# A change to a kernel

A Trainium2 kernel in raw Bass. Each change is traced through the code before it is run; then its result is given, and at the end why.

## The inputs

From the reference program:

~~~python
kernel_name = 'mk_seq_preln_d1_jaxref_r8_60cff7'
_drawn_inputs = setup_inputs
def setup_inputs(seed: int=0):
    np.random.seed(seed)
    _w = jnp.asarray
    def _L0_attn_setup():
        import jax, jax.numpy as jnp
        import numpy as np
        D_MODEL, D_STATE, BATCH, SEQ_LEN = (128, 64, 4, 512)
        key = jax.random.key(seed)
        k1, k2, k3, k4 = jax.random.split(key, 4)
        x = jax.random.normal(k1, (BATCH, SEQ_LEN, D_MODEL), dtype=jnp.float32)
        A = jax.random.normal(k2, (D_STATE, D_STATE), dtype=jnp.float32) * 0.01
        B = jax.random.normal(k3, (D_STATE, D_MODEL), dtype=jnp.float32) * 0.01
        C = jax.random.normal(k4, (D_MODEL, D_STATE), dtype=jnp.float32) * 0.01
        D = jnp.ones((D_MODEL,), dtype=jnp.float32)
        return {'x': x, 'A': A, 'B': B, 'C': C, 'D': D}
    _L0_attn_in = _L0_attn_setup()
    def _L0_ffn_setup():
        import jax, jax.numpy as jnp
        import numpy as np
        B, S, H, F, E = (1, 256, 128, 256, 8)
        def _swiglu(x, wg, wu, wd):
            return jax.nn.silu(x @ wg.T) * (x @ wu.T) @ wd.T
        key = jax.random.key(seed)
        ks = jax.random.split(key, 8)
        sc = 1.0 / np.sqrt(H)
        scf = 1.0 / np.sqrt(F)
        return {'hidden_states': jax.random.normal(ks[0], (B, S, H), jnp.float32), 'gate_w': jax.random.normal(ks[1], (E, H), jnp.float32) * sc, 'shared_gate': jax.random.normal(ks[2], (F, H), jnp.float32) * sc, 'shared_up': jax.random.normal(ks[3], (F, H), jnp.float32) * sc, 'shared_down': jax.random.normal(ks[4], (H, F), jnp.float32) * scf, 'r_gate': jax.random.normal(ks[5], (E, F, H), jnp.float32) * sc, 'r_up': jax.random.normal(ks[6], (E, F, H), jnp.float32) * sc, 'r_down': jax.random.normal(ks[7], (E, H, F), jnp.float32) * scf}
    _L0_ffn_in = _L0_ffn_setup()
    _d = {'L0_attn_x': _L0_attn_in['x'], 'L0_attn_A': _L0_attn_in['A'], 'L0_attn_B': _L0_attn_in['B'], 'L0_attn_C': _L0_attn_in['C'], 'L0_attn_D': _L0_attn_in['D'], 'L0_ffn_gate_w': _L0_ffn_in['gate_w'], 'L0_ffn_shared_gate': _L0_ffn_in['shared_gate'], 'L0_ffn_shared_up': _L0_ffn_in['shared_up'], 'L0_ffn_shared_down': _L0_ffn_in['shared_down'], 'L0_ffn_r_gate': _L0_ffn_in['r_gate'], 'L0_ffn_r_up': _L0_ffn_in['r_up'], 'L0_ffn_r_down': _L0_ffn_in['r_down']}
    _x0 = _d['L0_attn_x']
    _d['L0_attn_x'] = jax.random.normal(jax.random.fold_in(jax.random.key(seed), 1), (16, 512, 128), dtype=_x0.dtype)
    del _x0
    return _d
def setup_inputs(seed=0):
    import zlib
    import numpy as np
    out = dict(_drawn_inputs(seed))
    spreads = {'L0_attn_D': (1.0, 0.2)}
    factors = {'L0_attn_A': 35.827, 'L0_attn_B': 4.788, 'L0_attn_C': 4.686}
    for name, (base, spread) in spreads.items():
        noise = np.random.default_rng([zlib.crc32(name.encode()), seed]).standard_normal(out[name].shape)
        drawn = base * np.exp(spread * noise) if base else spread * noise
        out[name] = jnp.asarray(drawn.astype(out[name].dtype))
    for name, factor in factors.items():
        out[name] = (out[name] * factor).astype(out[name].dtype)
    return out
~~~

## The kernel

This version passes the check below. Parts that the changes do not touch are left out, as marked.

~~~python
from contextlib import ExitStack
import numpy as np
import concourse.bass as bass
from concourse import mybir
P = 128
F32 = mybir.dt.float32
F16 = mybir.dt.float16
I32 = mybir.dt.int32
ALU = mybir.AluOpType
ACT = mybir.ActivationFunctionType
AX = mybir.AxisListType.X
SH = 2
SLOTS = P * SH
ROW = 136
PITCH = 66
REGION = PITCH * P
BIG_EXPONENT = 0x7F800000
LN_EPS = 1e-5
X_SCALE = 256.0
W_SCALE = 1024.0
H_SCALE = 0.25
XRING = 12
XTRING = 4
HRING = 4
ROUTE = 5
EARLY = 12
GROUP = 2
def columns(widths):
    out, c0 = {}, 0
    for name, width in widths:
        out[name] = slice(c0, c0 + width)
        c0 += width
    return out, c0
def const_layout(E, GT, TILES):
    return columns((("identity", P), ("b_w", P // 2), ("c_w", P), ("a_col", 1), ("d_col", 1), ("router", E),
                    ("numbers", E), ("segment", E * (GT + 1)), ("region", E), ("ones_e", E),
                    ("tile_no", TILES)))
def after(engine, semaphore, count):
    if count > 0:
        engine.wait_ge(semaphore, count)
def block_kernel(nc, x, weights, consts, tri_ones, token_ids, pads, out):
    BATCH, SEQ, D = x.shape
    N = D // 2
    F = 2 * D
    EW = weights.shape[2] // F
    E = EW - 1
    FC = F // P
    T = BATCH * SEQ
    NT = T // P
    BT = SEQ // P
    PT = 2 * BT
    PAIRS = BATCH // 2
    BLOCKS = BATCH
    TILES = NT // SH + E - 1
    assert D == P and FC == 2 and SEQ == 512 and REGION % SLOTS == 0
    GT = GROUP * PT
    GROUPS = PAIRS // GROUP
    LAST = PAIRS - 1
    col, CW = const_layout(E, GT, TILES)
    table = nc.dram_tensor("table", (E * REGION + E * SLOTS, ROW), F32, kind="Internal").ap()
    table_tiles = table.rearrange("(n p s) r -> n p s r", p=P, s=SH)
    with ExitStack() as ctx:
        def sb(name, shape, dtype=F32):
            return ctx.enter_context(nc.sbuf_tensor(name, shape, dtype))
        def sem(name):
            return ctx.enter_context(nc.semaphore(name))
        x1 = sb("x1", [P, NT, D])
        rows = sb("rows", [P, NT, ROW])
        n2T_hi = sb("n2T_hi", [P, T], F16)
        n2T_lo = sb("n2T_lo", [P, T], F16)
        w_split = sb("w_split", [P, 3, EW, 2, F], F16)
        w_full = sb("w_full", [P, 3, EW * F])
        w_line = w_full[:].rearrange("p k f -> p (k f)")
# ... lines 74 to 76 left out
        ids = sb("ids", [P, NT], I32)
# ... lines 78 to 88 left out
        l_scale = sb("l_scale", [P, 1])
# ... lines 90 to 92 left out
        o_scale = sb("o_scale", [P, 3])
# ... lines 94 to 105 left out
        nb2 = [sb(f"nb2_{k}", [P, PT]) for k in range(2)]
# ... lines 107 to 109 left out
        before = [sb(f"before{k}", [P, E, GT + 1], F16) for k in range(2)]
        picked = sb("picked", [P, GT, E])
        tanh = sb("tanh", [P, XRING, SH])
        score = sb("score", [P, XRING, SH])
# ... lines 114 to 127 left out
        hid_lo = [sb(f"hid_lo{k}", [P, SEQ], F16) for k in range(HRING)]
        x_ring = w_line[:, 0:XRING * SH * ROW].rearrange("p (k s r) -> p k s r", k=XRING, s=SH)
        x_in = [x_ring[:, k] for k in range(XRING)]
        result = [w_line[:, XRING * SH * ROW + SLOTS * k:XRING * SH * ROW + SLOTS * (k + 1)] for k in range(XRING)]
        xT_hi = [sb(f"xT_hi{k}", [P, SLOTS], F16) for k in range(XTRING)]
        xT_lo = [sb(f"xT_lo{k}", [P, SLOTS], F16) for k in range(XTRING)]
        bank = [ctx.enter_context(nc.psum_tensor(f"bank{k}", [P, 512], F32)) for k in range(8)]
        identity = const[:, col["identity"]]
# ... lines 136 to 147 left out
        gate_bank, up_bank, down_bank, tile_bank = (bank[0:2], bank[2:4], bank[4:6], bank[6:8])
# ... lines 149 to 163 left out
        s_rowset, s_idset, s_dummy = sem("rows_cleared"), sem("row_ids_set"), sem("dummy_rows_stored")
# ... lines 165 to 180 left out
        s_rank, s_picked, s_place = sem("ranks_ready"), sem("picked_ready"), sem("place_ready")
        s_tanh, s_score, s_scaled = sem("tile_tanh_ready"), sem("tile_score_ready"), sem("tile_scaled")
        s_scattered = [sem(f"rows_scattered{k}") for k in range(4)]
        s_count, s_map = sem("expert_counts_ready"), sem("tile_map_steps")
        s_g, s_u, s_silu, s_hid = sem("sh_gate"), sem("sh_up"), sem("sh_silu"), sem("sh_hidden")
        s_hh, s_hl, s_o, s_base = sem("sh_hidden_hi"), sem("sh_hidden_lo"), sem("sh_down"), sem("sh_base")
        s_out = sem("output_stored")
        s_xin = [sem(f"tile_loaded{k}") for k in range(XRING)]
        s_xt, s_xh, s_xl = sem("tile_transposed"), sem("tile_hi"), sem("tile_lo")
        r_g, r_u, r_silu, r_hid = sem("ro_gate"), sem("ro_up"), sem("ro_silu"), sem("ro_hidden")
        r_hh, r_hl, r_o, r_out = sem("ro_hidden_hi"), sem("ro_hidden_lo"), sem("ro_down"), sem("result_ready")
        s_stored = [sem(f"result_stored{k}") for k in range(XRING)]
        MAP = 12
        x_tiles = x.rearrange("b (t p) d -> p (b t) d", p=P)
        out_tiles = out[0:T, :].rearrange("(n p) d -> p n d", p=P)
        block = ctx.enter_context(nc.Block())
        @block.sync
        def _(sp):
            def load_x(q):
                sp.dma_start(x1[:, PT * q:PT * (q + 1), :], x_tiles[:, PT * q:PT * (q + 1), :]).then_inc(s_x[q], 16)
            load_x(0)
            sp.dma_start(const[:], consts).then_inc(s_const, 16)
            load_x(1)
            sp.dma_start(tri[:], tri_ones[:, 0:P]).then_inc(s_tri, 16)
            sp.dma_start(ones[:], tri_ones[:, P:2 * P]).then_inc(s_tri, 16)
            sp.dma_start(ids[:], token_ids).then_inc(s_ids, 16)
            for k in range(3):
                sp.dma_start(w_full[:, k, :], weights[k]).then_inc(s_w[k], 16)
            for q in range(2, PAIRS):
                load_x(q)
            sp.dma_start(table[E * REGION:, :], pads[E * SLOTS:, :]).then_inc(s_dummy, 16)
            row_reg = [nc.sync.alloc_register(f"row{k}") for k in range(2)]
            def load_tile(j):
                k = j % XRING
                after(sp, s_stored[k], 16 * SH * (j // XRING))
                nc.sync.reg_load(row_reg[j % 2], tile_rows[0:1, j:j + 1])
                row = nc.sync.snap(row_reg[j % 2], min_val=0, max_val=E * REGION // SLOTS + E - 1)
                sp.dma_start(x_in[k], table_tiles[bass.ds(row, 1)].rearrange("o p s r -> (o p) s r")).then_inc(s_xin[k], 16)
            def store_pads(e):
                nc.sync.reg_load(row_reg[e % 2], pad_place[0:1, e:e + 1])
                row = nc.sync.snap(row_reg[e % 2], min_val=0, max_val=E * REGION - SLOTS)
                sp.dma_start(table[bass.ds(row, SLOTS), :], pads[e * SLOTS:(e + 1) * SLOTS, :]).then_inc(s_padded, 16)
            sp.wait_ge(s_map, 1)
            for e in range(E):
                store_pads(e)
            sp.wait_ge(s_wlo, 3 * 2)
            sp.wait_ge(s_map, MAP)
            sp.wait_ge(s_dummy, 16)
            sp.wait_ge(s_padded, 16 * E)
            for k in range(4):
                sp.wait_ge(s_scattered[k], 16 * NT // 4)
            for j in range(TILES):
                load_tile(j)
            sp.wait_ge(s_out, 16 * BLOCKS)
        @block.tensor
        def _(pe):
            mm = nc.tensor.matmul
# ... lines 238 to 265 left out
            def transpose_n2(q, b):
                pe.wait_ge(s_n2, q * 2 + b + 1)
                after(pe, s_lo, q * 2 + b - 1)
                for t in range(BT):
                    i = q * PT + BT * b + t
                    last = nc.tensor.transpose(bank[5 + b][:, P * t:P * (t + 1)], rows[:, i, 0:D], identity)
                last.then_inc(s_t2, 1)
            def logits(g):
                if g == 0:
# ... lines 275 to 294 left out
            def counts():
                pe.wait_ge(s_picked, GROUPS)
                mm(count_bank, ones[:], before[(GROUPS - 1) % 2][:, :, GT], start=True, stop=True).then_inc(s_count, 1)
            def weight_top():
                pe.wait_ge(s_wmax, 4)
                nc.tensor.transpose(top_bank, w_max[:], identity).then_inc(s_wtop, 1)
            def weight_two():
                pe.wait_ge(s_ones, 1)
                pe.wait_ge(s_diag, 4)
                mm(two_bank, ones_f[:], w_diag[:], start=True, stop=True).then_inc(s_wtwo, 1)
            def shared_gate_up(b):
                tok = slice(b * SEQ, (b + 1) * SEQ)
                for c in range(FC):
                    f = slice(P * c, P * (c + 1))
                    for kind, banks, used, done in ((0, gate_bank, s_silu, s_g), (1, up_bank, s_hid, s_u)):
                        after(pe, used, b * FC + (c - FC + 1))
                        o = banks[c][:]
                        mm(o, w_split[:, kind, 0, 0, f], n2T_hi[:, tok], start=True, stop=False)
                        mm(o, w_split[:, kind, 0, 0, f], n2T_lo[:, tok], start=False, stop=False)
                        mm(o, w_split[:, kind, 0, 1, f], n2T_hi[:, tok], start=False, stop=True).then_inc(done, 1)
            def shared_down(b):
                par = b % 2
                pe.wait_ge(s_hl, b * FC + FC)
                after(pe, s_base, b - 1)
                for t in range(BT):
                    tok = slice(P * t, P * (t + 1))
                    o = down_bank[par][:, tok]
                    for c in range(FC):
                        f = slice(P * c, P * (c + 1))
                        hi, lo = hid_hi[2 * par + c][:, tok], hid_lo[2 * par + c][:, tok]
                        mm(o, hi, w_split[:, 2, 0, 0, f], start=(c == 0), stop=False)
                        mm(o, hi, w_split[:, 2, 0, 1, f], start=False, stop=False)
                        last = mm(o, lo, w_split[:, 2, 0, 0, f], start=False, stop=(c == FC - 1))
                last.then_inc(s_o, 1)
            def transpose_tile(j):
                pe.wait_ge(s_scaled, j + 1)
                after(pe, s_xl, j - 1)
                for s in range(SH):
                    last = nc.tensor.transpose(tile_bank[j % 2][:, P * s:P * (s + 1)], x_in[j % XRING][:, s, 0:D], identity)
                last.then_inc(s_xt, 1)
            w_flat = w_split[:].rearrange("p k e h f -> p (k e h f)")
            expert_reg = [nc.tensor.alloc_register(f"expert{k}") for k in range(3)]
            def load_expert(j):
                nc.tensor.reg_load(expert_reg[j % 3], tile_weights[0:1, j:j + 1])
# ... lines 339 to 354 left out
            def routed_down(j):
                pe.wait_ge(r_hl, j + 1)
                after(pe, r_out, j - 1)
                k = j % HRING
                e = expert(j)
                for s in range(SH):
                    o = down_bank[j % 2][:, P * s:P * (s + 1)]
                    for c in range(FC):
                        slot = slice(SLOTS * c + P * s, SLOTS * c + P * (s + 1))
                        mm(o, hid_hi[k][:, slot], w_of(2, e, 0, c), start=(c == 0), stop=False)
                        mm(o, hid_hi[k][:, slot], w_of(2, e, 1, c), start=False, stop=False)
                        last = mm(o, hid_lo[k][:, slot], w_of(2, e, 0, c), start=False, stop=(c == FC - 1))
                last.then_inc(r_o, 1)
# ... lines 368 to 388 left out
            pe.wait_ge(s_n1T, PAIRS * 2)
            pe.wait_ge(s_h, PAIRS)
            pe.wait_ge(s_x1, PAIRS * 2)
            for b in range(EARLY):
                shared_gate_up(b)
                if b == 0:
                    transpose_n2(LAST, 0)
# ... lines 396 to 404 left out
            pe.wait_ge(s_map, MAP)
            pe.wait_ge(s_wlo, 6)
            load_expert(0)
            shared_down(EARLY - 1)
            transpose_tile(0)
            transpose_tile(1)
            pe.wait_ge(s_silu, EARLY * FC)
            pe.wait_ge(s_hid, EARLY * FC)
            for j in range(TILES):
                if j + 2 < TILES:
                    transpose_tile(j + 2)
                routed_gate_up(j)
                if j == 0:
                    pe.wait_ge(s_base, EARLY)
                if j >= 2:
                    routed_down(j - 2)
                if j + 1 < TILES:
                    load_expert(j + 1)
            for b in range(EARLY, BLOCKS):
                if b == EARLY:
                    pe.wait_ge(r_silu, TILES)
                    routed_down(TILES - 2)
                    pe.wait_ge(r_hid, TILES)
                shared_gate_up(b)
                if b == EARLY:
                    routed_down(TILES - 1)
                    pe.wait_ge(r_out, TILES)
                if b > EARLY:
                    shared_down(b - 1)
            shared_down(BLOCKS - 1)
        @block.scalar
        def _(act):
            run = nc.scalar.activation
            def std1(q):
                act.wait_ge(s_mv1, q + 1)
                after(act, s_r1, 2 * (q - 1))
                run(sd1[q % 2][:], mv1[q % 2][:, :, 1], ACT.Sqrt, bias=eps1[:, 0:1]).then_inc(s_sd1, 1)
            def std2(q):
                act.wait_ge(s_mv2, q + 1)
# ... lines 444 to 453 left out
            def copy_n1T(q, b):
                act.wait_ge(s_t1, q * 2 + b + 1)
                after(act, s_y, q)
                run(n1T[b][:], bank[b][:], ACT.Copy).then_inc(s_n1T, 1)
            def norm2(q):
                act.wait_ge(s_nb2, q + 1)
                for t in range(PT):
                    i = q * PT + t
                    last = run(rows[:, i, 0:D], x1[:, i, :], ACT.Identity, bias=nb2[q % 2][:, t:t + 1],
                               scale=r2[q % 2][:, t:t + 1])
                    if t % BT == BT - 1:
                        last.then_inc(s_n2, 1)
            def split_hi(q, b):
                act.wait_ge(s_t2, q * 2 + b + 1)
                tok = slice((q * 2 + b) * SEQ, (q * 2 + b + 1) * SEQ)
                run(n2T_hi[:, tok], bank[5 + b][:], ACT.Copy).then_inc(s_hi, 1)
            def router_hi():
                act.wait_ge(s_scale, 3)
                run(router_split[:, 0, :], router_f, ACT.Copy, scale=w_mul[:, 0:1]).then_inc(s_rhi, 1)
            def weights_hi(k):
                act.wait_ge(s_scale, 3)
# ... lines 475 to 499 left out
            def shared_silu(s, c):
                act.wait_ge(s_g, s + 1)
                after(act, s_hid, s - 1)
                run(silu[c], gate_bank[c][:], ACT.Silu, scale=g_scale[:, 0:1]).then_inc(s_silu, 1)
            def shared_hi(s, c, b):
                act.wait_ge(s_hid, s + 1)
                after(act, s_o, b - 1)
                run(hid_hi[2 * (b % 2) + c][:], hid[c][:], ACT.Copy).then_inc(s_hh, 1)
            def tile_score(j):
                tiles = range(j, min(j + 2, TILES))
                of = slice(j % XRING, j % XRING + len(tiles))
                for i in tiles:
                    act.wait_ge(s_xin[i % XRING], 16 * (i // XRING + 1))
                run(tanh[:, of, :], x_ring[:, of, :, D + 1], ACT.Tanh, scale=l_scale[:, 0:1]).then_inc(s_tanh, 1)
                act.wait_ge(s_tanh, j // 2 + 1)
                after(act, s_scaled, j + len(tiles) - XRING)
                run(score[:, of, :], tanh[:, of, :], ACT.Identity, bias=half[:, 0:1], scale=0.5).then_inc(s_score, 1)
            def tile_hi(j):
                act.wait_ge(s_xt, j + 1)
                after(act, r_u, j - XTRING + 1)
                run(xT_hi[j % XTRING][:], tile_bank[j % 2][:, 0:SLOTS], ACT.Copy).then_inc(s_xh, 1)
            def routed_silu(j):
                act.wait_ge(r_g, j + 1)
                after(act, r_hid, j - 1)
                run(silu[j % 2], gate_bank[j % 2][:], ACT.Silu, scale=g_scale[:, 0:1]).then_inc(r_silu, 1)
            def routed_hi(j):
                act.wait_ge(r_hid, j + 1)
                after(act, r_o, j - HRING + 1)
                run(hid_hi[j % HRING][:], hid[j % 2][:], ACT.Copy).then_inc(r_hh, 1)
            def routed_result(j):
                k = j % XRING
                act.wait_ge(r_o, j + 1)
                after(act, s_stored[k], 16 * SH * (j // XRING))
                run(result[k], down_bank[j % 2][:, 0:SLOTS], ACT.Copy, scale=o_scale[:, 0:1]).then_inc(r_out, 1)
            for b in range(EARLY + 1):
                if b >= 1:
                    shared_hi(b * FC - 1, 1, b - 1)
                if b < EARLY:
                    shared_silu(b * FC, 0)
                    shared_silu(b * FC + 1, 1)
                if b == 0:
                    split_hi(LAST, 0)
                    split_hi(LAST, 1)
                if b < EARLY:
                    shared_hi(b * FC, 0, b)
            act.wait_ge(s_hid, EARLY * FC)
            act.wait_ge(s_o, EARLY)
            act.wait_ge(s_wlo, 6)
            tile_score(0)
            for j in range(-2, TILES + 1):
                if j % 2 == 0 and j + 4 < TILES:
                    tile_score(j + 4)
                if j + 2 < TILES:
                    tile_hi(j + 2)
                if 0 <= j - 1 < TILES:
                    routed_hi(j - 1)
                if 0 <= j < TILES:
                    routed_silu(j)
                if j >= 2:
                    routed_result(j - 2)
            act.wait_ge(r_hid, TILES)
            for b in range(EARLY, BLOCKS + 1):
                if b > EARLY:
                    shared_hi(b * FC - 1, 1, b - 1)
                if b < BLOCKS:
                    shared_silu(b * FC, 0)
                    if b == EARLY:
                        routed_result(TILES - 1)
                    shared_silu(b * FC + 1, 1)
                    if b == EARLY:
                        act.wait_ge(r_o, TILES)
                    shared_hi(b * FC, 0, b)
        @block.vector
        def _(dve):
            v = nc.vector
            def norm1_stats(q):
# ... lines 576 to 614 left out
            def norm2_scales(q):
# ... lines 616 to 618 left out
                dve.wait_ge(s_r2, 2 * q + 2)
                v.tensor_tensor(out=nb2[q % 2][:], in0=minus_mean2[q % 2], in1=r2[q % 2][:], op=ALU.mult).then_inc(s_nb2, 1)
            def split_lo(q):
                for b in range(2):
                    tok = slice((q * 2 + b) * SEQ, (q * 2 + b + 1) * SEQ)
                    dve.wait_ge(s_hi, q * 2 + b + 1)
                    v.tensor_tensor(out=n2T_lo[:, tok], in0=bank[5 + b][:], in1=n2T_hi[:, tok],
                                    op=ALU.subtract).then_inc(s_lo, 1)
            def route(g):
                step = g * ROUTE
                lg = logit_bank.rearrange("p (t e) -> p t e", t=GT)
                tops = rows[:, g * GT:(g + 1) * GT, D + 1]
                hot = one_hot[g % 2][:, :, 1:GT + 1].rearrange("p e t -> p t e")
                if g == 0:
                    dve.wait_ge(s_rowset, 1)
                dve.wait_ge(s_logit, g + 1)
                v.tensor_reduce(tops, lg, AX, ALU.max).then_inc(s_route, 1)
                dve.wait_ge(s_route, step + 1)
                v.tensor_tensor(out=is_top[:], in0=lg, in1=tops[:, :, None].to_broadcast([P, GT, E]),
                                op=ALU.is_equal).then_inc(s_route, 1)
                dve.wait_ge(s_route, step + 2)
                v.tensor_tensor(out=is_top[:], in0=numbers, in1=is_top[:], op=ALU.mult).then_inc(s_route, 1)
                dve.wait_ge(s_route, step + 3)
                v.tensor_reduce(first_top[:], is_top[:], AX, ALU.min).then_inc(s_route, 1)
                dve.wait_ge(s_route, step + 4)
                v.tensor_tensor(out=hot, in0=numbers, in1=first_top[:, :, None].to_broadcast([P, GT, E]),
                                op=ALU.is_equal).then_inc(s_route, 1)
                dve.wait_ge(s_route, step + 5)
                dve.wait_ge(s_carry, g + 1)
                v.tensor_tensor_scan(before[g % 2][:].rearrange("p e t -> p (e t)"), segment,
                                     one_hot[g % 2][:].rearrange("p e t -> p (e t)"), 0.0,
                                     ALU.mult, ALU.add).then_inc(s_before, 1)
                if g + 1 < GROUPS:
                    dve.wait_ge(s_before, g + 1)
                    v.tensor_copy(one_hot[(g + 1) % 2][:, :, 0], before[g % 2][:, :, GT]).then_inc(s_carry, 1)
            def places(g):
                dve.wait_ge(s_rank, g + 1)
                v.tensor_tensor(out=picked[:], in0=rank_bank, in1=one_hot[g % 2][:, :, 1:GT + 1].rearrange("p e t -> p t e"),
                                op=ALU.mult).then_inc(s_picked, 1)
                dve.wait_ge(s_picked, g + 1)
                with nc.allow_low_precision(reason="whole numbers below 2**17 converted on the write"):
                    v.tensor_reduce(place[:, g * GT:(g + 1) * GT], picked[:], AX, ALU.add).then_inc(s_place, 1)
# ... lines 661 to 702 left out
            def routed_weights_lo(k):
                dve.wait_ge(s_whi, 2 * k + 2)
                v.scalar_tensor_tensor(out=w_split[:, k, 1:EW, 1, :],
                                       in0=w_full[:, k, F:].rearrange("p (e f) -> p e f", e=E),
                                       scalar=w_mul[:, 1 + k:2 + k], in1=w_split[:, k, 1:EW, 0, :],
                                       op0=ALU.mult, op1=ALU.subtract).then_inc(s_wlo, 1)
# ... lines 709 to 768 left out
            def shared_hidden(s, c):
                dve.wait_ge(s_u, s + 1)
                dve.wait_ge(s_silu, s + 1)
                after(dve, s_hl, s - 1)
                v.scalar_tensor_tensor(out=hid[c][:], in0=up_bank[c][:], scalar=h_scale[:, 0:1], in1=silu[c],
                                       op0=ALU.mult, op1=ALU.mult).then_inc(s_hid, 1)
            def shared_lo(s, c, b):
                par = b % 2
                dve.wait_ge(s_hh, s + 1)
                after(dve, s_o, b - 1)
                v.tensor_tensor(out=hid_lo[2 * par + c][:], in0=hid[c][:], in1=hid_hi[2 * par + c][:],
                                op=ALU.subtract).then_inc(s_hl, 1)
            def base(b):
                own = x1[:, b * BT:(b + 1) * BT, :]
                dve.wait_ge(s_o, b + 1)
                v.scalar_tensor_tensor(out=own, in0=down_bank[b % 2][:].rearrange("p (t d) -> p t d", t=BT),
                                       scalar=o_scale[:, 0:1], in1=own, op0=ALU.mult, op1=ALU.add).then_inc(s_base, 1)
            def tile_scale(j):
                k = j % XRING
                dve.wait_ge(s_score, j // 2 + 1)
                for s in range(SH):
                    last = v.tensor_scalar(x_in[k][:, s, 0:D], x_in[k][:, s, 0:D], score[:, k, s:s + 1], None, ALU.mult)
                last.then_inc(s_scaled, 1)
            dve.wait_ge(s_scale, 5)
            places(GROUPS - 2)
            for b in range(EARLY + 1):
                if b >= 1:
                    shared_lo(b * FC - 1, 1, b - 1)
                if b < EARLY:
                    shared_hidden(b * FC, 0)
                    shared_hidden(b * FC + 1, 1)
                if b == 0:
                    split_lo(LAST)
                if b < EARLY:
                    shared_lo(b * FC, 0, b)
                if b >= 1:
                    base(b - 1)
                if b == 1:
                    route(GROUPS - 1)
                if b == 2:
                    places(GROUPS - 1)
                if b == 3:
                    tile_map()
                if b in (4, 6, 8):
                    routed_weights_lo(b // 2 - 2)
            def tile_lo(j):
                dve.wait_ge(s_xh, j + 1)
                after(dve, r_u, j - XTRING + 1)
                v.tensor_tensor(out=xT_lo[j % XTRING][:], in0=tile_bank[j % 2][:, 0:SLOTS], in1=xT_hi[j % XTRING][:],
                                op=ALU.subtract).then_inc(s_xl, 1)
            def routed_hidden(j):
                dve.wait_ge(r_u, j + 1)
                dve.wait_ge(r_silu, j + 1)
                after(dve, r_hh, j - 1)
                v.scalar_tensor_tensor(out=hid[j % 2][:], in0=up_bank[j % 2][:], scalar=h_scale[:, 0:1], in1=silu[j % 2],
                                       op0=ALU.mult, op1=ALU.mult).then_inc(r_hid, 1)
            def routed_lo(j):
                k = j % HRING
                dve.wait_ge(r_hh, j + 1)
                after(dve, r_o, j - HRING + 1)
                v.tensor_tensor(out=hid_lo[k][:], in0=hid[j % 2][:], in1=hid_hi[k][:], op=ALU.subtract).then_inc(r_hl, 1)
            dve.wait_ge(s_hh, EARLY * FC)
            dve.wait_ge(s_o, EARLY)
            tile_scale(0)
            tile_scale(1)
            for j in range(-2, TILES + 1):
                if j + 4 < TILES:
                    tile_scale(j + 4)
                if j + 2 < TILES:
                    tile_lo(j + 2)
                if 0 <= j - 1 < TILES:
                    routed_lo(j - 1)
                if 0 <= j < TILES:
                    routed_hidden(j)
            dve.wait_ge(r_hh, TILES)
            dve.wait_ge(r_hl, TILES)
            for b in range(EARLY, BLOCKS + 1):
                if b > EARLY:
                    shared_lo(b * FC - 1, 1, b - 1)
                if b < BLOCKS:
                    shared_hidden(b * FC, 0)
                    shared_hidden(b * FC + 1, 1)
                    if b == EARLY:
                        dve.wait_ge(r_o, TILES)
                    shared_lo(b * FC, 0, b)
                if b > EARLY:
                    base(b - 1)
        @block.gpsimd
        def _(pool):
            g = nc.gpsimd
            def scatter_row(i):
                pool.wait_ge(s_place, i // GT + 1)
                g.indirect_dma_start(table[:, :], bass.IndirectOffsetOnAxis(ap=place[:, i:i + 1], axis=0),
                                     rows[:, i, :], None).then_inc(s_scattered[i % 4], 16)
            g.memset(ones_f[:], 1.0).then_inc(s_ones, 1)
            g.memset(rows[:, :, D:ROW], 0.0).then_inc(s_rowset, 1)
            pool.wait_ge(s_ids, 16)
            pool.wait_ge(s_rowset, 1)
            g.tensor_copy(rows[:, :, D].bitcast(I32), ids[:]).then_inc(s_idset, 1)
            pool.wait_ge(s_idset, 1)
            for i in range(NT):
                scatter_row(i)
            def scatter_result(j):
                k = j % XRING
                pool.wait_ge(r_out, j + 1)
                for s in range(SH):
                    g.indirect_dma_start(out[:, :],
                                         bass.IndirectOffsetOnAxis(ap=x_in[k][:, s, D:D + 1].bitcast(I32), axis=0),
                                         result[k][:, P * s:P * (s + 1)], None).then_inc(s_stored[k], 16)
            def add_base(b):
                pool.wait_ge(s_base, b + 1)
                g.dma_start(out_tiles[:, b * BT:(b + 1) * BT, :], x1[:, b * BT:(b + 1) * BT, :],
                            accum_op=ALU.add).then_inc(s_out, 16)
            for j in range(TILES):
                scatter_result(j)
            for k in range(XRING):
                pool.wait_ge(s_stored[k], 16 * SH * ((TILES - 1 - k) // XRING + 1))
            for b in range(BLOCKS):
                add_base(b)
            pool.wait_ge(s_out, 16 * BLOCKS)
def kernel(L0_attn_x, L0_attn_A, L0_attn_B, L0_attn_C, L0_attn_D, L0_ffn_gate_w, L0_ffn_shared_gate,
           L0_ffn_shared_up, L0_ffn_shared_down, L0_ffn_r_gate, L0_ffn_r_up, L0_ffn_r_down):
    import concourse.bacc as bacc
    from concourse.bass_utils import run_bass_kernel_spmd
    x = np.ascontiguousarray(L0_attn_x)
    BATCH, SEQ, D = x.shape
    tokens = BATCH * SEQ
    E = L0_ffn_gate_w.shape[0]
    F = L0_ffn_shared_gate.shape[0]
    def with_shared(shared, routed):
        return np.concatenate([np.asarray(shared)[None], np.asarray(routed)], axis=0)
# ... lines 900 to 910 left out
    for name, value in (
            ("identity", np.eye(P)), ("b_w", np.asarray(L0_attn_B).T), ("c_w", np.concatenate([cT, cT], axis=0)),
            ("a_col", np.tile(np.diagonal(np.asarray(L0_attn_A)), 2)[:, None]), ("d_col", np.asarray(L0_attn_D)[:, None]),
# ... lines 914 to 917 left out
    earlier = np.triu(np.ones((P, P), np.float16), 1)
    token_ids = (np.arange(token_tiles)[None, :] * P + np.arange(P)[:, None]).astype(np.int32)
    pads = np.zeros((2 * E * 2 * P, ROW), np.float32)
    pads.view(np.int32)[:, P] = tokens + np.arange(len(pads))
    arrays = {
        "x": x,
        "weights": np.ascontiguousarray(np.stack([gate, up, down])),
# ... lines 925 to 930 left out
    args = {n: nc.dram_tensor(f"in_{n}", a.shape, mybir.dt.from_np(a.dtype), kind="ExternalInput").ap()
            for n, a in arrays.items()}
    out = nc.dram_tensor("out", (tokens + len(pads), D), F32, kind="ExternalOutput").ap()
    block_kernel(nc, **args, out=out)
    result = run_bass_kernel_spmd(nc, [{f"in_{n}": a for n, a in arrays.items()}], core_ids=[0])
    return result.results[0]["out"][:tokens].reshape(BATCH, SEQ, D)
~~~

## The check

Each version is built for the chip and then run in the instruction-level simulator with its race detector on. The run must end, and the outputs must be finite and agree with the reference within bounds. A version can fail by a data race, a semaphore race, a deadlock, NaN or inf, wrong values, a read of memory that it has not written, or a refusal by the build. The simulator fills memory that was never written with NaN and refuses most reads of bytes that still belong to an earlier tile.

## Change 1, to the kernel above

~~~diff
--- before.py
+++ after.py
@@ -11,7 +11,7 @@
 AX = mybir.AxisListType.X
 SH = 2
 SLOTS = P * SH
-ROW = 136
+ROW = 264
 PITCH = 66
 REGION = PITCH * P
 BIG_EXPONENT = 0x7F800000
@@ -23,7 +23,8 @@
 XTRING = 4
 HRING = 4
 ROUTE = 5
-EARLY = 12
+LATE = 6
+MIDDLE = 3
 GROUP = 2
 def columns(widths):
     out, c0 = {}, 0
@@ -51,6 +52,8 @@
     PT = 2 * BT
     PAIRS = BATCH // 2
     BLOCKS = BATCH
+    EARLY = BLOCKS - LATE
+    FIRST = EARLY + MIDDLE
     TILES = NT // SH + E - 1
     assert D == P and FC == 2 and SEQ == 512 and REGION % SLOTS == 0
     GT = GROUP * PT
@@ -64,8 +67,11 @@
             return ctx.enter_context(nc.sbuf_tensor(name, shape, dtype))
         def sem(name):
             return ctx.enter_context(nc.semaphore(name))
-        x1 = sb("x1", [P, NT, D])
         rows = sb("rows", [P, NT, ROW])
+        x1 = rows[:, :, 0:D]
+        n2 = rows[:, :, D:2 * D]
+        row_id = rows[:, :, 2 * D]
+        row_top = rows[:, :, 2 * D + 1]
         n2T_hi = sb("n2T_hi", [P, T], F16)
         n2T_lo = sb("n2T_lo", [P, T], F16)
         w_split = sb("w_split", [P, 3, EW, 2, F], F16)
@@ -128,7 +134,6 @@
         hid_lo = [sb(f"hid_lo{k}", [P, SEQ], F16) for k in range(HRING)]
         x_ring = w_line[:, 0:XRING * SH * ROW].rearrange("p (k s r) -> p k s r", k=XRING, s=SH)
         x_in = [x_ring[:, k] for k in range(XRING)]
-        result = [w_line[:, XRING * SH * ROW + SLOTS * k:XRING * SH * ROW + SLOTS * (k + 1)] for k in range(XRING)]
         xT_hi = [sb(f"xT_hi{k}", [P, SLOTS], F16) for k in range(XTRING)]
         xT_lo = [sb(f"xT_lo{k}", [P, SLOTS], F16) for k in range(XTRING)]
         bank = [ctx.enter_context(nc.psum_tensor(f"bank{k}", [P, 512], F32)) for k in range(8)]
@@ -184,6 +189,7 @@
         s_count, s_map = sem("expert_counts_ready"), sem("tile_map_steps")
         s_g, s_u, s_silu, s_hid = sem("sh_gate"), sem("sh_up"), sem("sh_silu"), sem("sh_hidden")
         s_hh, s_hl, s_o, s_base = sem("sh_hidden_hi"), sem("sh_hidden_lo"), sem("sh_down"), sem("sh_base")
+        s_late = sem("sh_late_ready")
         s_out = sem("output_stored")
         s_xin = [sem(f"tile_loaded{k}") for k in range(XRING)]
         s_xt, s_xh, s_xl = sem("tile_transposed"), sem("tile_hi"), sem("tile_lo")
@@ -191,6 +197,8 @@
         r_hh, r_hl, r_o, r_out = sem("ro_hidden_hi"), sem("ro_hidden_lo"), sem("ro_down"), sem("result_ready")
         s_stored = [sem(f"result_stored{k}") for k in range(XRING)]
         MAP = 12
+        def block_of(b):
+            return (b + LATE) % BLOCKS
         x_tiles = x.rearrange("b (t p) d -> p (b t) d", p=P)
         out_tiles = out[0:T, :].rearrange("(n p) d -> p n d", p=P)
         block = ctx.enter_context(nc.Block())
@@ -231,7 +239,7 @@
                 sp.wait_ge(s_scattered[k], 16 * NT // 4)
             for j in range(TILES):
                 load_tile(j)
-            sp.wait_ge(s_out, 16 * BLOCKS)
+            sp.wait_ge(s_out, 16 * LATE)
         @block.tensor
         def _(pe):
             mm = nc.tensor.matmul
@@ -268,7 +276,7 @@
                 after(pe, s_lo, q * 2 + b - 1)
                 for t in range(BT):
                     i = q * PT + BT * b + t
-                    last = nc.tensor.transpose(bank[5 + b][:, P * t:P * (t + 1)], rows[:, i, 0:D], identity)
+                    last = nc.tensor.transpose(bank[5 + b][:, P * t:P * (t + 1)], n2[:, i, :], identity)
                 last.then_inc(s_t2, 1)
             def logits(g):
                 if g == 0:
@@ -303,7 +311,7 @@
                 pe.wait_ge(s_diag, 4)
                 mm(two_bank, ones_f[:], w_diag[:], start=True, stop=True).then_inc(s_wtwo, 1)
             def shared_gate_up(b):
-                tok = slice(b * SEQ, (b + 1) * SEQ)
+                tok = slice(block_of(b) * SEQ, (block_of(b) + 1) * SEQ)
                 for c in range(FC):
                     f = slice(P * c, P * (c + 1))
                     for kind, banks, used, done in ((0, gate_bank, s_silu, s_g), (1, up_bank, s_hid, s_u)):
@@ -315,7 +323,8 @@
             def shared_down(b):
                 par = b % 2
                 pe.wait_ge(s_hl, b * FC + FC)
-                after(pe, s_base, b - 1)
+                after(pe, s_base, min(b - 1, EARLY))
+                after(pe, s_late, b - 1 - EARLY)
                 for t in range(BT):
                     tok = slice(P * t, P * (t + 1))
                     o = down_bank[par][:, tok]
@@ -330,7 +339,7 @@
                 pe.wait_ge(s_scaled, j + 1)
                 after(pe, s_xl, j - 1)
                 for s in range(SH):
-                    last = nc.tensor.transpose(tile_bank[j % 2][:, P * s:P * (s + 1)], x_in[j % XRING][:, s, 0:D], identity)
+                    last = nc.tensor.transpose(tile_bank[j % 2][:, P * s:P * (s + 1)], x_in[j % XRING][:, s, D:2 * D], identity)
                 last.then_inc(s_xt, 1)
             w_flat = w_split[:].rearrange("p k e h f -> p (k e h f)")
             expert_reg = [nc.tensor.alloc_register(f"expert{k}") for k in range(3)]
@@ -389,7 +398,7 @@
             pe.wait_ge(s_n1T, PAIRS * 2)
             pe.wait_ge(s_h, PAIRS)
             pe.wait_ge(s_x1, PAIRS * 2)
-            for b in range(EARLY):
+            for b in range(FIRST):
                 shared_gate_up(b)
                 if b == 0:
                     transpose_n2(LAST, 0)
@@ -405,31 +414,31 @@
             pe.wait_ge(s_map, MAP)
             pe.wait_ge(s_wlo, 6)
             load_expert(0)
-            shared_down(EARLY - 1)
+            shared_down(FIRST - 1)
             transpose_tile(0)
             transpose_tile(1)
-            pe.wait_ge(s_silu, EARLY * FC)
-            pe.wait_ge(s_hid, EARLY * FC)
+            pe.wait_ge(s_silu, FIRST * FC)
+            pe.wait_ge(s_hid, FIRST * FC)
             for j in range(TILES):
                 if j + 2 < TILES:
                     transpose_tile(j + 2)
                 routed_gate_up(j)
                 if j == 0:
-                    pe.wait_ge(s_base, EARLY)
+                    pe.wait_ge(s_late, MIDDLE)
                 if j >= 2:
                     routed_down(j - 2)
                 if j + 1 < TILES:
                     load_expert(j + 1)
-            for b in range(EARLY, BLOCKS):
-                if b == EARLY:
+            for b in range(FIRST, BLOCKS):
+                if b == FIRST:
                     pe.wait_ge(r_silu, TILES)
                     routed_down(TILES - 2)
                     pe.wait_ge(r_hid, TILES)
                 shared_gate_up(b)
-                if b == EARLY:
+                if b == FIRST:
                     routed_down(TILES - 1)
                     pe.wait_ge(r_out, TILES)
-                if b > EARLY:
+                if b > FIRST:
                     shared_down(b - 1)
             shared_down(BLOCKS - 1)
         @block.scalar
@@ -459,7 +468,7 @@
                 act.wait_ge(s_nb2, q + 1)
                 for t in range(PT):
                     i = q * PT + t
-                    last = run(rows[:, i, 0:D], x1[:, i, :], ACT.Identity, bias=nb2[q % 2][:, t:t + 1],
+                    last = run(n2[:, i, :], x1[:, i, :], ACT.Identity, bias=nb2[q % 2][:, t:t + 1],
                                scale=r2[q % 2][:, t:t + 1])
                     if t % BT == BT - 1:
                         last.then_inc(s_n2, 1)
@@ -505,15 +514,28 @@
                 act.wait_ge(s_hid, s + 1)
                 after(act, s_o, b - 1)
                 run(hid_hi[2 * (b % 2) + c][:], hid[c][:], ACT.Copy).then_inc(s_hh, 1)
+            def late_base(b):
+                n = block_of(b)
+                act.wait_ge(s_o, b + 1)
+                if b == EARLY:
+                    for k in range(4):
+                        act.wait_ge(s_scattered[k], 16 * LATE * BT // 4)
+                run(x1[:, n * BT:(n + 1) * BT, :], down_bank[b % 2][:].rearrange("p (t d) -> p t d", t=BT), ACT.Copy,
+                    scale=o_scale[:, 0:1]).then_inc(s_late, 1)
             def tile_score(j):
                 tiles = range(j, min(j + 2, TILES))
                 of = slice(j % XRING, j % XRING + len(tiles))
                 for i in tiles:
                     act.wait_ge(s_xin[i % XRING], 16 * (i // XRING + 1))
-                run(tanh[:, of, :], x_ring[:, of, :, D + 1], ACT.Tanh, scale=l_scale[:, 0:1]).then_inc(s_tanh, 1)
+                run(tanh[:, of, :], x_ring[:, of, :, 2 * D + 1], ACT.Tanh, scale=l_scale[:, 0:1]).then_inc(s_tanh, 1)
                 act.wait_ge(s_tanh, j // 2 + 1)
-                after(act, s_scaled, j + len(tiles) - XRING)
                 run(score[:, of, :], tanh[:, of, :], ACT.Identity, bias=half[:, 0:1], scale=0.5).then_inc(s_score, 1)
+            def tile_scale(j):
+                k = j % XRING
+                act.wait_ge(s_score, j // 2 + 1)
+                for s in range(SH):
+                    last = run(x_in[k][:, s, D:2 * D], x_in[k][:, s, D:2 * D], ACT.Copy, scale=score[:, k, s:s + 1])
+                last.then_inc(s_scaled, 1)
             def tile_hi(j):
                 act.wait_ge(s_xt, j + 1)
                 after(act, r_u, j - XTRING + 1)
@@ -526,26 +548,25 @@
                 act.wait_ge(r_hid, j + 1)
                 after(act, r_o, j - HRING + 1)
                 run(hid_hi[j % HRING][:], hid[j % 2][:], ACT.Copy).then_inc(r_hh, 1)
-            def routed_result(j):
-                k = j % XRING
-                act.wait_ge(r_o, j + 1)
-                after(act, s_stored[k], 16 * SH * (j // XRING))
-                run(result[k], down_bank[j % 2][:, 0:SLOTS], ACT.Copy, scale=o_scale[:, 0:1]).then_inc(r_out, 1)
-            for b in range(EARLY + 1):
+            for b in range(FIRST + 1):
                 if b >= 1:
                     shared_hi(b * FC - 1, 1, b - 1)
-                if b < EARLY:
+                if b < FIRST:
                     shared_silu(b * FC, 0)
                     shared_silu(b * FC + 1, 1)
                 if b == 0:
                     split_hi(LAST, 0)
                     split_hi(LAST, 1)
-                if b < EARLY:
+                if b < FIRST:
                     shared_hi(b * FC, 0, b)
-            act.wait_ge(s_hid, EARLY * FC)
-            act.wait_ge(s_o, EARLY)
+                if b > EARLY:
+                    late_base(b - 1)
+            act.wait_ge(s_hid, FIRST * FC)
+            act.wait_ge(s_o, FIRST)
             act.wait_ge(s_wlo, 6)
             tile_score(0)
+            tile_scale(0)
+            tile_scale(1)
             for j in range(-2, TILES + 1):
                 if j % 2 == 0 and j + 4 < TILES:
                     tile_score(j + 4)
@@ -553,22 +574,22 @@
                     tile_hi(j + 2)
                 if 0 <= j - 1 < TILES:
                     routed_hi(j - 1)
+                if j + 4 < TILES:
+                    tile_scale(j + 4)
                 if 0 <= j < TILES:
                     routed_silu(j)
-                if j >= 2:
-                    routed_result(j - 2)
             act.wait_ge(r_hid, TILES)
-            for b in range(EARLY, BLOCKS + 1):
-                if b > EARLY:
+            for b in range(FIRST, BLOCKS + 1):
+                if b > FIRST:
                     shared_hi(b * FC - 1, 1, b - 1)
                 if b < BLOCKS:
                     shared_silu(b * FC, 0)
-                    if b == EARLY:
-                        routed_result(TILES - 1)
                     shared_silu(b * FC + 1, 1)
-                    if b == EARLY:
+                    if b == FIRST:
                         act.wait_ge(r_o, TILES)
                     shared_hi(b * FC, 0, b)
+                if b > FIRST:
+                    late_base(b - 1)
         @block.vector
         def _(dve):
             v = nc.vector
@@ -627,7 +648,7 @@
             def route(g):
                 step = g * ROUTE
                 lg = logit_bank.rearrange("p (t e) -> p t e", t=GT)
-                tops = rows[:, g * GT:(g + 1) * GT, D + 1]
+                tops = row_top[:, g * GT:(g + 1) * GT]
                 hot = one_hot[g % 2][:, :, 1:GT + 1].rearrange("p e t -> p t e")
                 if g == 0:
                     dve.wait_ge(s_rowset, 1)
@@ -779,38 +800,33 @@
                 v.tensor_tensor(out=hid_lo[2 * par + c][:], in0=hid[c][:], in1=hid_hi[2 * par + c][:],
                                 op=ALU.subtract).then_inc(s_hl, 1)
             def base(b):
-                own = x1[:, b * BT:(b + 1) * BT, :]
+                n = block_of(b)
+                own = x1[:, n * BT:(n + 1) * BT, :]
                 dve.wait_ge(s_o, b + 1)
                 v.scalar_tensor_tensor(out=own, in0=down_bank[b % 2][:].rearrange("p (t d) -> p t d", t=BT),
                                        scalar=o_scale[:, 0:1], in1=own, op0=ALU.mult, op1=ALU.add).then_inc(s_base, 1)
-            def tile_scale(j):
-                k = j % XRING
-                dve.wait_ge(s_score, j // 2 + 1)
-                for s in range(SH):
-                    last = v.tensor_scalar(x_in[k][:, s, 0:D], x_in[k][:, s, 0:D], score[:, k, s:s + 1], None, ALU.mult)
-                last.then_inc(s_scaled, 1)
             dve.wait_ge(s_scale, 5)
             places(GROUPS - 2)
-            for b in range(EARLY + 1):
+            for b in range(FIRST + 1):
                 if b >= 1:
                     shared_lo(b * FC - 1, 1, b - 1)
-                if b < EARLY:
+                if b < FIRST:
                     shared_hidden(b * FC, 0)
                     shared_hidden(b * FC + 1, 1)
                 if b == 0:
                     split_lo(LAST)
-                if b < EARLY:
+                if b < FIRST:
                     shared_lo(b * FC, 0, b)
-                if b >= 1:
+                if 1 <= b <= EARLY:
                     base(b - 1)
                 if b == 1:
                     route(GROUPS - 1)
                 if b == 2:
                     places(GROUPS - 1)
-                if b == 3:
+                if b == 5:
                     tile_map()
-                if b in (4, 6, 8):
-                    routed_weights_lo(b // 2 - 2)
+                if b in (7, 8, 9):
+                    routed_weights_lo(b - 7)
             def tile_lo(j):
                 dve.wait_ge(s_xh, j + 1)
                 after(dve, r_u, j - XTRING + 1)
@@ -827,65 +843,76 @@
                 dve.wait_ge(r_hh, j + 1)
                 after(dve, r_o, j - HRING + 1)
                 v.tensor_tensor(out=hid_lo[k][:], in0=hid[j % 2][:], in1=hid_hi[k][:], op=ALU.subtract).then_inc(r_hl, 1)
-            dve.wait_ge(s_hh, EARLY * FC)
-            dve.wait_ge(s_o, EARLY)
-            tile_scale(0)
-            tile_scale(1)
+            def routed_result(j):
+                own = x_in[j % XRING][:, :, 0:D]
+                dve.wait_ge(r_o, j + 1)
+                v.scalar_tensor_tensor(out=own, in0=down_bank[j % 2][:, 0:SLOTS].rearrange("p (s d) -> p s d", s=SH),
+                                       scalar=o_scale[:, 0:1], in1=own, op0=ALU.mult, op1=ALU.add).then_inc(r_out, 1)
+            dve.wait_ge(s_hh, FIRST * FC)
+            dve.wait_ge(s_o, FIRST)
             for j in range(-2, TILES + 1):
-                if j + 4 < TILES:
-                    tile_scale(j + 4)
                 if j + 2 < TILES:
                     tile_lo(j + 2)
+                if j >= 2:
+                    routed_result(j - 2)
                 if 0 <= j - 1 < TILES:
                     routed_lo(j - 1)
                 if 0 <= j < TILES:
                     routed_hidden(j)
             dve.wait_ge(r_hh, TILES)
             dve.wait_ge(r_hl, TILES)
-            for b in range(EARLY, BLOCKS + 1):
-                if b > EARLY:
+            for b in range(FIRST, BLOCKS + 1):
+                if b > FIRST:
                     shared_lo(b * FC - 1, 1, b - 1)
                 if b < BLOCKS:
                     shared_hidden(b * FC, 0)
+                    if b == FIRST:
+                        routed_result(TILES - 1)
                     shared_hidden(b * FC + 1, 1)
-                    if b == EARLY:
+                    if b == FIRST:
                         dve.wait_ge(r_o, TILES)
                     shared_lo(b * FC, 0, b)
-                if b > EARLY:
-                    base(b - 1)
         @block.gpsimd
         def _(pool):
             g = nc.gpsimd
+            scattered = [0]
             def scatter_row(i):
                 pool.wait_ge(s_place, i // GT + 1)
+                k = scattered[0] % 4
+                scattered[0] += 1
                 g.indirect_dma_start(table[:, :], bass.IndirectOffsetOnAxis(ap=place[:, i:i + 1], axis=0),
-                                     rows[:, i, :], None).then_inc(s_scattered[i % 4], 16)
+                                     rows[:, i, :], None).then_inc(s_scattered[k], 16)
             g.memset(ones_f[:], 1.0).then_inc(s_ones, 1)
-            g.memset(rows[:, :, D:ROW], 0.0).then_inc(s_rowset, 1)
+            g.memset(rows[:, :, 2 * D:ROW], 0.0).then_inc(s_rowset, 1)
             pool.wait_ge(s_ids, 16)
             pool.wait_ge(s_rowset, 1)
-            g.tensor_copy(rows[:, :, D].bitcast(I32), ids[:]).then_inc(s_idset, 1)
+            g.tensor_copy(row_id.bitcast(I32), ids[:]).then_inc(s_idset, 1)
             pool.wait_ge(s_idset, 1)
-            for i in range(NT):
+            for i in range(LATE * BT):
                 scatter_row(i)
+            for b in range(EARLY):
+                pool.wait_ge(s_base, b + 1)
+                for t in range(BT):
+                    scatter_row(block_of(b) * BT + t)
             def scatter_result(j):
                 k = j % XRING
                 pool.wait_ge(r_out, j + 1)
                 for s in range(SH):
                     g.indirect_dma_start(out[:, :],
-                                         bass.IndirectOffsetOnAxis(ap=x_in[k][:, s, D:D + 1].bitcast(I32), axis=0),
-                                         result[k][:, P * s:P * (s + 1)], None).then_inc(s_stored[k], 16)
-            def add_base(b):
-                pool.wait_ge(s_base, b + 1)
-                g.dma_start(out_tiles[:, b * BT:(b + 1) * BT, :], x1[:, b * BT:(b + 1) * BT, :],
+                                         bass.IndirectOffsetOnAxis(ap=x_in[k][:, s, 2 * D:2 * D + 1].bitcast(I32), axis=0),
+                                         x_in[k][:, s, 0:D], None).then_inc(s_stored[k], 16)
+            def add_late(b):
+                n = block_of(b)
+                pool.wait_ge(s_late, b - EARLY + 1)
+                g.dma_start(out_tiles[:, n * BT:(n + 1) * BT, :], x1[:, n * BT:(n + 1) * BT, :],
                             accum_op=ALU.add).then_inc(s_out, 16)
             for j in range(TILES):
                 scatter_result(j)
             for k in range(XRING):
                 pool.wait_ge(s_stored[k], 16 * SH * ((TILES - 1 - k) // XRING + 1))
-            for b in range(BLOCKS):
-                add_base(b)
-            pool.wait_ge(s_out, 16 * BLOCKS)
+            for b in range(EARLY, BLOCKS):
+                add_late(b)
+            pool.wait_ge(s_out, 16 * LATE)
 def kernel(L0_attn_x, L0_attn_A, L0_attn_B, L0_attn_C, L0_attn_D, L0_ffn_gate_w, L0_ffn_shared_gate,
            L0_ffn_shared_up, L0_ffn_shared_down, L0_ffn_r_gate, L0_ffn_r_up, L0_ffn_r_down):
     import concourse.bacc as bacc
@@ -918,7 +945,7 @@
     earlier = np.triu(np.ones((P, P), np.float16), 1)
     token_ids = (np.arange(token_tiles)[None, :] * P + np.arange(P)[:, None]).astype(np.int32)
     pads = np.zeros((2 * E * 2 * P, ROW), np.float32)
-    pads.view(np.int32)[:, P] = tokens + np.arange(len(pads))
+    pads.view(np.int32)[:, 2 * P] = tokens + np.arange(len(pads))
     arrays = {
         "x": x,
         "weights": np.ascontiguousarray(np.stack([gate, up, down])),
~~~

### Trace

1. The diff in order.
- ROW 136 to 264; EARLY=12 becomes LATE=6, MIDDLE=3, and with BATCH=16: EARLY=10, FIRST=13.
- `x1`, `n2`, `row_id`, `row_top` become views of `rows`; `result` is removed.
- New semaphore `s_late`, new `block_of(b)=(b+6)%16`; SP waits `s_out` 96.
- PE: transposes read `n2` and `x_in[..., D:2D]`; `shared_down` waits on `s_base` and `s_late`; bounds use FIRST.
- ACT: `late_base` and `tile_scale` added, `routed_result` removed, one `s_scaled` wait dropped.
- DVE: `base` goes through `block_of`, `routed_result` is an in-place add, `tile_map` at b=5, `routed_weights_lo` at 7, 8, 9.
- Pool: 24 rows scattered first, then 40 after `s_base`; `add_late` for six blocks.
- Host: pad ids move to column 256.

2. Space. Old `x1` is 64·128·4=32768 B and old `rows` 64·136·4=34816 B, together 67584. New `rows` is 64·264·4=67584. The ring needs 12·2·264=6336 floats; `w_full` has 3·9·256=6912. Both fit, with no SBUF growth.

3. Columns. Residual 0:128, normalised row 128:256, id 256, top 257, zeros from memset of 256:264. The id copy waits on `s_rowset`, and so does `route(0)`. `x1` is loaded by `load_x`, `n2` by `norm2`. The pads supply every column, with the id at 256. All bytes have a writer.

4. Does the reordered shared work read unwritten `n2T`? Trip b=0 reads block 6, b=9 reads block 15, b=10 reads block 0. Blocks 14 and 15 are split at b=0 of ACT and DVE. PE at b=8, c=0 waits `s_silu` ≥ 15; silu 14 follows `split_hi` on ACT and itself waited for `s_hid` ≥ 13, which follows `split_lo` on DVE. Ordered. Blocks up to 13 belong to pairs before LAST, whose driver lines are left out; nothing printed contradicts their being ready.

5. Down banks. b=11 writes bank 1 after `s_base` ≥ 10, so base(9) has read it. b=12 writes bank 0 after `s_late` ≥ 1, so late_base(10) has read it. `s_late` ≥ 3 at j=0 precedes the first `routed_down`. b=14 waits `s_late` ≥ 3 and b=15 waits ≥ 4, the latter covering late_base(13) on bank 1. For b=13, `r_out` ≥ TILES covers the routed readers. Closed.

6. Arithmetic. Early blocks carry x1 plus shared output in the table row, and `routed_result` adds the routed output. Late blocks carry x1 only; `late_base` replaces x1 with the scaled shared output, and `add_late` accumulates it after every `s_stored` total. Each term counts once.

7. Tile scale on ACT. `tile_score(j)` waits for both `s_xin`, and `tile_scale` waits `s_score` ≥ j//2+1. The dropped `s_scaled` wait protected `score` slots from another engine's reader. Reloading slot j, which `tile_score(j)` waits for, itself waits for `s_stored` of j−12, downstream of `s_scaled`. Closed.

8. Routed result on DVE. It touches `x_in[:, :, 0:D]` without its own `s_xin` wait. `r_o` ≥ j+1 follows the matmuls, which follow `s_scaled`, which follows ACT's `s_xin` wait. The scatter waits `r_out`, and the slot reload waits both its stores. One PSUM input and one SBUF input are legal for DVE.

9. Deadlock. DVE trip j needs `r_o` ≥ j−1 from PE `routed_down(j-2)`, which needs `r_hl` ≥ j−1 (DVE trip j−1) and `r_out` ≥ j−3 (trip j−2). At j=TILES, PE reaches `routed_down(TILES-2)` once `r_silu` ≥ TILES, already met. `routed_down(TILES-1)` needs `routed_lo(TILES-1)`, issued before DVE waits for it. Late trips: `shared_hi(27)` waits for `s_hid` 28, given by `shared_hidden(27)` at b=13. No cycle is found in the printed lines; the waits inside `routed_gate_up` are left out.

10. Final scatter counts. Rows 0 to 23 give six DMAs per semaphore, rows 24 to 63 ten more, since the counter k equals i%4. The total is 16·16=256, matching SP's `16 * NT // 4`. SP's wait needs every increment, so it is unambiguous.

11. The new middle wait: `act.wait_ge(s_scattered[k], 16 * LATE * BT // 4)` = 96. Can anything but the first six DMAs on a semaphore supply those 96? The Pool code goes from `for i in range(LATE * BT)` straight to `pool.wait_ge(s_base, b + 1)` and scatters row 24 on the same semaphore 0. `s_base` ≥ 1 comes from DVE's base(0), which waits for `s_o`; neither depends on an earlier scatter landing. So the seventh DMA on semaphore 0 may be in flight with the sixth, and more follow up to the sixteenth.

12. Is that harmless through queue order? The Trainium skill, page on DMA: Bandwidth & Descriptors, says each of 16 engines posts its own increment, and that two DMAs in flight on one semaphore can let a wait pass before the earlier one has landed. Example: the sixth DMA has 15 of 16 increments, the seventh has one, and the value is 96. ACT passes and `run(x1[:, n * BT:...])` overwrites blocks 0 to 5, which that sixth scatter reads.

13. Does another wait before `late_base(10)` close it? It has `s_o` ≥ 11, coming from PE work. `shared_down(10)` waits for `s_base` ≥ 9 and `s_hl`; none waits for `s_scattered`. SP's full wait lies on another queue and gates only loads. In time the first 24 scatters probably finish long before, but no line orders the later increments against this threshold. Other DMA waits in the kernel count a total, or a ring slot whose next DMAs follow the store wait; this one alone is a partial count on a shared stream.

14. Weighing. Layout, arithmetic, banks and the loop handshake hold. The unordered increments against the 96 threshold occur on every run as structure, whichever way the timing falls; the overwrite of x1 is its consequence. The forecast is a semaphore race at `late_base(10)`. What remains uncertain is whether a detector treats one Pool queue's scatters as ordered.

Verdict before the run: it fails with a semaphore race (chance of passing: 36 in 100).

### Result

The version failed with a semaphore race.

~~~text
SemaphoreRace: Activation (I-6391) waits for semaphore $162 rows_scattered0 >= 96, which can be met by Pool (I-8369) (incremented it to 16), Pool (I-8385) (incremented it to 32), Pool (I-8401) (incremented it to 48), Pool (I-8417) (incremented it to 64), Pool (I-8433) (incremented it to 80), Pool (I-8449) (incremented it to 96) and also by Pool (I-8534) (incremented it to 176), Pool (I-8551) (incremented it to 192), Pool (I-8568) (incremented it to 208), Pool (I-8585) (incremented it to 224), Pool (I-8602) (incremented it to 240), Pool (I-8619) (incremented it to 256): on hardware the wait may pass after either.
~~~

## Trying a fix

Step 11 found it: Activation's wait for `rows_scattered0` >= 96 counts the six Pool increments to 96, yet those listed to 176 through 256 can also meet it. Pool must observe 96 on all four semaphores before scattering again, which orders every later increment after the counted ones.

~~~diff
--- before.py
+++ after.py
@@ -891,4 +891,6 @@
             for i in range(LATE * BT):
                 scatter_row(i)
+            for k in range(4):
+                pool.wait_ge(s_scattered[k], 16 * LATE * BT // 4)
             for b in range(EARLY):
                 pool.wait_ge(s_base, b + 1)
~~~

Rows 0 to 23 give each semaphore six increments, so Pool's wait for 96 is a full count when it runs. Every later scatter is issued after those six have landed, so it cannot stand in for one in Activation's wait. SP's total of 256 is unchanged. Pool waits only on scatters already issued, so no cycle arises. The remaining risk is a second fault that the first one hid, perhaps in the left-out lines. Chance of passing: 86 in 100.

The patched version passed the check.

The pass confirms that Pool's wait closes the race; the patched version was not run on a chip. It cures the fault and gives up the overlap between the first 24 scatters and the other 40. "Pool must observe 96 on all four semaphores" is too strong: a separate set of semaphores for the first 24 rows, each waited on for its total, would also serve by the same rule.

## Why change 1 failed

A wait is sound when each increment outside its count is ordered after the wait or after the increments that it counts. The increments that the message lists to 176 through 256 are ordered after neither. The Trainium skill's page on DMA says that a later DMA's early increments can fill the count of an earlier one. In the original kernel SP waited on these semaphores for their total alone.

The output can be wrong on hardware: with 15 engines through seven DMAs, the count is 105 while one engine may still have to read row 0. The message does not list the seventh increment; this example rests on the printed Pool code, where no wait before the seventh DMA is for the first six to land.

The trace in hindsight. The forecast was right, and step 11 decided it.

Step 12 is false in "overwrites blocks 0 to 5, which that sixth scatter reads". The guarded `late_base(10)` writes `block_of(10)` = 0, which is rows 0 to 3. The sixth scatter on semaphore 0 reads row 20, in block 5. Block 5 is written by `late_base(15)`, after the routed tiles, whose loads follow SP's full wait for 256. The exposed writes are blocks 0 to 2, from `late_base(10)` to `late_base(12)`.

The result settles the doubt in step 14: the checker does not take the scatters of one Pool queue as ordered for this wait. The patched version orders them with a wait on Pool. Steps 4 and 9 rested partly on left-out lines.

To carry over. When a change adds a wait for part of a DMA semaphore's final total, check whether every later DMA on that semaphore is issued after that wait, or after the DMAs that it counts have landed. Then name which block the guarded write really touches.
